# Start-up overlap and per-step reordering of the attention pipeline: double-buffered `parts_out`, first batch's query spreading shared with the scalar queue, reordered loads and Pool/SP steps

A Trainium2 kernel in raw Bass, reviewed for correctness before it was run.

## The reference

~~~python
import numpy as np
import jax
import jax.numpy as jnp
def _softmax(x, axis=-1):
    return jax.nn.softmax(x, axis=axis)
def _gelu(x):
    return jax.nn.gelu(x, approximate=True)
def _silu(x):
    return jax.nn.silu(x)
def _sigmoid(x):
    return jax.nn.sigmoid(x)
def _layernorm(x, axis=-1, eps=1e-05):
    m = jnp.mean(x, axis=axis, keepdims=True)
    v = jnp.var(x, axis=axis, keepdims=True)
    return (x - m) / jnp.sqrt(v + eps)
def _scatter_add(tgt, idx, src, axis=0):
    return tgt.at[idx].add(src)
def _segment_sum(src, seg, n):
    return jax.ops.segment_sum(src, seg, n)
kernel_name = 'mk_seq_preln_d1_jaxref_r8_f6f91c'
def setup_inputs(seed: int=0):
    np.random.seed(seed)
    _w = jnp.asarray
    def _L0_attn_setup():
        import jax, jax.numpy as jnp
        import numpy as np
        NUM_HEAD = 16
        D_Q = 64
        D_KV = 64
        ROPE_BASE = 10000.0
        def _cos_sin(seq_len, dim):
            pos = jnp.arange(seq_len, dtype=jnp.float32)[:, None]
            ids = jnp.arange(dim // 2, dtype=jnp.float32)
            theta = ROPE_BASE ** (-2.0 * ids) / (dim // 2)
            r = pos * theta[None, :]
            return (jnp.cos(r), jnp.sin(r))
        def _rope(x, cos, sin):
            b, s, d = x.shape
            xv = x.reshape(b, s, d // 2, 2)
            x0, x1 = (xv[..., 0], xv[..., 1])
            out = jnp.stack([x0 * cos - x1 * sin, x1 * cos + x0 * sin], axis=-1)
            return out.reshape(b, s, d)
        key = jax.random.key(seed)
        ks = jax.random.split(key, 10)
        d_model, d_q, d_kv = (128, D_Q, D_KV)
        b, s = (2, 256)
        w = lambda k, i, o: jax.random.normal(k, (i, o), dtype=jnp.float32) * 0.02
        return {'x': jax.random.normal(ks[0], (b, s, d_model), dtype=jnp.float32), 'Wd_q_w': w(ks[1], d_model, d_q), 'Wd_q_b': jnp.zeros((d_q,), jnp.float32), 'Wu_q_w': w(ks[2], d_q, d_model), 'Wu_q_b': jnp.zeros((d_model,), jnp.float32), 'Wq_r_w': w(ks[3], d_q, d_model), 'Wq_r_b': jnp.zeros((d_model,), jnp.float32), 'Wk_r_w': w(ks[4], d_model, d_model), 'Wk_r_b': jnp.zeros((d_model,), jnp.float32), 'Wd_kv_w': w(ks[5], d_model, d_kv), 'Wd_kv_b': jnp.zeros((d_kv,), jnp.float32), 'Wu_k_w': w(ks[6], d_kv, d_model), 'Wu_k_b': jnp.zeros((d_model,), jnp.float32), 'Wu_v_w': w(ks[7], d_kv, d_model), 'Wu_v_b': jnp.zeros((d_model,), jnp.float32), 'Wo_w': w(ks[8], d_model, d_model), 'Wo_b': jnp.zeros((d_model,), jnp.float32)}
    _L0_attn_in = _L0_attn_setup()
    def _L0_ffn_setup():
        import jax, jax.numpy as jnp
        import numpy as np
        B, S, D_MODEL, D_FF, N_EXPERTS, TOP_K = (4, 128, 128, 512, 24, 2)
        key = jax.random.key(seed)
        ks = jax.random.split(key, 7)
        sd = 1.0 / np.sqrt(D_MODEL)
        sf = 1.0 / np.sqrt(D_FF)
        return {'x': jax.random.normal(ks[0], (B, S, D_MODEL), jnp.float32), 'gate_w': jax.random.uniform(ks[1], (D_MODEL, N_EXPERTS), jnp.float32, -sd, sd), 'gate_b': jax.random.uniform(ks[2], (N_EXPERTS,), jnp.float32, -sd, sd), 'w1': jax.random.uniform(ks[3], (N_EXPERTS, D_MODEL, D_FF), jnp.float32, -sd, sd), 'b1': jax.random.uniform(ks[4], (N_EXPERTS, D_FF), jnp.float32, -sd, sd), 'w2': jax.random.uniform(ks[5], (N_EXPERTS, D_FF, D_MODEL), jnp.float32, -sf, sf), 'b2': jax.random.uniform(ks[6], (N_EXPERTS, D_MODEL), jnp.float32, -sf, sf)}
    _L0_ffn_in = _L0_ffn_setup()
    _d = {'L0_attn_x': _L0_attn_in['x'], 'L0_attn_Wd_q_w': _L0_attn_in['Wd_q_w'], 'L0_attn_Wd_q_b': _L0_attn_in['Wd_q_b'], 'L0_attn_Wu_q_w': _L0_attn_in['Wu_q_w'], 'L0_attn_Wu_q_b': _L0_attn_in['Wu_q_b'], 'L0_attn_Wq_r_w': _L0_attn_in['Wq_r_w'], 'L0_attn_Wq_r_b': _L0_attn_in['Wq_r_b'], 'L0_attn_Wk_r_w': _L0_attn_in['Wk_r_w'], 'L0_attn_Wk_r_b': _L0_attn_in['Wk_r_b'], 'L0_attn_Wd_kv_w': _L0_attn_in['Wd_kv_w'], 'L0_attn_Wd_kv_b': _L0_attn_in['Wd_kv_b'], 'L0_attn_Wu_k_w': _L0_attn_in['Wu_k_w'], 'L0_attn_Wu_k_b': _L0_attn_in['Wu_k_b'], 'L0_attn_Wu_v_w': _L0_attn_in['Wu_v_w'], 'L0_attn_Wu_v_b': _L0_attn_in['Wu_v_b'], 'L0_attn_Wo_w': _L0_attn_in['Wo_w'], 'L0_attn_Wo_b': _L0_attn_in['Wo_b'], 'L0_ffn_gate_w': _L0_ffn_in['gate_w'], 'L0_ffn_gate_b': _L0_ffn_in['gate_b'], 'L0_ffn_w1': _L0_ffn_in['w1'], 'L0_ffn_b1': _L0_ffn_in['b1'], 'L0_ffn_w2': _L0_ffn_in['w2'], 'L0_ffn_b2': _L0_ffn_in['b2']}
    _x0 = _d['L0_attn_x']
    _d['L0_attn_x'] = jax.random.normal(jax.random.fold_in(jax.random.key(seed), 1), (16, 256, 128), dtype=_x0.dtype)
    del _x0
    return _d
def reference(L0_attn_x, L0_attn_Wd_q_w, L0_attn_Wd_q_b, L0_attn_Wu_q_w, L0_attn_Wu_q_b, L0_attn_Wq_r_w, L0_attn_Wq_r_b, L0_attn_Wk_r_w, L0_attn_Wk_r_b, L0_attn_Wd_kv_w, L0_attn_Wd_kv_b, L0_attn_Wu_k_w, L0_attn_Wu_k_b, L0_attn_Wu_v_w, L0_attn_Wu_v_b, L0_attn_Wo_w, L0_attn_Wo_b, L0_ffn_gate_w, L0_ffn_gate_b, L0_ffn_w1, L0_ffn_b1, L0_ffn_w2, L0_ffn_b2):
    def _L0_attn_ref(x, Wd_q_w, Wd_q_b, Wu_q_w, Wu_q_b, Wq_r_w, Wq_r_b, Wk_r_w, Wk_r_b, Wd_kv_w, Wd_kv_b, Wu_k_w, Wu_k_b, Wu_v_w, Wu_v_b, Wo_w, Wo_b):
        import jax, jax.numpy as jnp
        import numpy as np
        NUM_HEAD = 16
        D_Q = 64
        D_KV = 64
        ROPE_BASE = 10000.0
        def _cos_sin(seq_len, dim):
            pos = jnp.arange(seq_len, dtype=jnp.float32)[:, None]
            ids = jnp.arange(dim // 2, dtype=jnp.float32)
            theta = ROPE_BASE ** (-2.0 * ids) / (dim // 2)
            r = pos * theta[None, :]
            return (jnp.cos(r), jnp.sin(r))
        def _rope(x, cos, sin):
            b, s, d = x.shape
            xv = x.reshape(b, s, d // 2, 2)
            x0, x1 = (xv[..., 0], xv[..., 1])
            out = jnp.stack([x0 * cos - x1 * sin, x1 * cos + x0 * sin], axis=-1)
            return out.reshape(b, s, d)
        b, s, d_model = x.shape
        h = NUM_HEAD
        hd = d_model // h
        scale = jnp.sqrt(jnp.float32(h + D_KV + D_Q))
        def heads(t):
            return t.reshape(b, s, h, hd).transpose(0, 2, 1, 3)
        cos, sin = _cos_sin(s, d_model)
        ct_q = x @ Wd_q_w + Wd_q_b
        qt_c = heads(ct_q @ Wu_q_w + Wu_q_b)
        qt_r = heads(_rope(ct_q @ Wq_r_w + Wq_r_b, cos, sin))
        query = qt_c + qt_r
        ct_kv = x @ Wd_kv_w + Wd_kv_b
        kt_c = heads(ct_kv @ Wu_k_w + Wu_k_b)
        kt_r = heads(_rope(x @ Wk_r_w + Wk_r_b, cos, sin))
        key = kt_c + kt_r
        value = heads(ct_kv @ Wu_v_w + Wu_v_b)
        attn = jnp.einsum('bhqd,bhkd->bhqk', query, key) / scale
        attn = jax.nn.softmax(attn, axis=-1)
        out = jnp.einsum('bhqk,bhkd->bhqd', attn, value)
        out = out.transpose(0, 2, 1, 3).reshape(b, s, d_model)
        return out @ Wo_w + Wo_b
    def _L0_ffn_ref(x, gate_w, gate_b, w1, b1, w2, b2):
        import jax, jax.numpy as jnp
        import numpy as np
        B, S, D_MODEL, D_FF, N_EXPERTS, TOP_K = (4, 128, 128, 512, 24, 2)
        b, s, d = x.shape
        xt = x.reshape(-1, d)
        t = xt.shape[0]
        scores = xt @ gate_w + gate_b
        topv, topi = jax.lax.top_k(scores, TOP_K)
        gates = jax.nn.softmax(topv, axis=-1)
        cw = jnp.zeros((t, N_EXPERTS), x.dtype).at[jnp.arange(t)[:, None], topi].add(gates)
        out = jnp.zeros_like(xt)
        for e in range(N_EXPERTS):
            h = jax.nn.gelu(xt @ w1[e] + b1[e], approximate=False)
            y = h @ w2[e] + b2[e]
            out = out + cw[:, e:e + 1] * y
        return out.reshape(b, s, d)
    x = L0_attn_x
    x = x + _L0_attn_ref(_layernorm(x, axis=-1), L0_attn_Wd_q_w, L0_attn_Wd_q_b, L0_attn_Wu_q_w, L0_attn_Wu_q_b, L0_attn_Wq_r_w, L0_attn_Wq_r_b, L0_attn_Wk_r_w, L0_attn_Wk_r_b, L0_attn_Wd_kv_w, L0_attn_Wd_kv_b, L0_attn_Wu_k_w, L0_attn_Wu_k_b, L0_attn_Wu_v_w, L0_attn_Wu_v_b, L0_attn_Wo_w, L0_attn_Wo_b)
    x = x + _L0_ffn_ref(_layernorm(x, axis=-1), L0_ffn_gate_w, L0_ffn_gate_b, L0_ffn_w1, L0_ffn_b1, L0_ffn_w2, L0_ffn_b2)
    return x
_drawn_inputs = setup_inputs
def setup_inputs(seed=0):
    import zlib
    import numpy as np
    out = dict(_drawn_inputs(seed))
    spreads = {'L0_attn_Wd_q_b': (0.0, 0.8),
     'L0_attn_Wu_q_b': (0.0, 0.8),
     'L0_attn_Wq_r_b': (0.0, 0.8),
     'L0_attn_Wk_r_b': (0.0, 0.8),
     'L0_attn_Wd_kv_b': (0.0, 0.768),
     'L0_attn_Wu_k_b': (0.0, 0.8),
     'L0_attn_Wu_v_b': (0.0, 0.1),
     'L0_attn_Wo_b': (0.0, 0.1)}
    factors = {'L0_attn_Wd_q_w': 8.0,
     'L0_attn_Wu_q_w': 8.0,
     'L0_attn_Wq_r_w': 8.0,
     'L0_attn_Wk_r_w': 8.0,
     'L0_attn_Wd_kv_w': 8.0,
     'L0_attn_Wu_k_w': 8.0,
     'L0_attn_Wu_v_w': 6.039,
     'L0_ffn_b1': 4.377,
     'L0_ffn_b2': 3.14}
    for name, (base, spread) in spreads.items():
        noise = np.random.default_rng([zlib.crc32(name.encode()), seed]).standard_normal(out[name].shape)
        drawn = base * np.exp(spread * noise) if base else spread * noise
        out[name] = jnp.asarray(drawn.astype(out[name].dtype))
    for name, factor in factors.items():
        out[name] = (out[name] * factor).astype(out[name].dtype)
    return out
~~~

## The kernel before

This version passed the check below.

Parts that the change does not touch are left out, as marked.

~~~python
from contextlib import ExitStack
import numpy as np
import concourse.bass as bass
from concourse import mybir
F32 = mybir.dt.float32
BF16 = mybir.dt.bfloat16
U32 = mybir.dt.uint32
I32 = mybir.dt.int32
ALU = mybir.AluOpType
ACT = mybir.ActivationFunctionType
AX = mybir.AxisListType
P = 128
NB, S, D = 16, 256, 128
H, HD = 16, 8
DQ = 64
NE, DF, TOPK = 24, 512, 2
FC = DF // P
QT = S // P
T = NB * S
NT = T // P
NG = 4
NQ = H // NG
NP = 3
VW = 32
KR = NP * NP * HD
SCALE = float(H + 2 * DQ) ** -0.5
EPS = 1e-5
REG = T + P
ROWW = D + 4
TILES = (TOPK * T + NE * (P - 1)) // P
UNROLL, SLOTS = 8, 8
TILES = -(-TILES // UNROLL) * UNROLL
CHUNK = 4
PADR = 16
EARLY = 24
assert (NB - 4) * S * TOPK - NE * (P - 1) >= EARLY * P and EARLY % UNROLL == 0
FIRST_PLAN, TAKEN, PADDED, PLAN = 13, 16, 20, 35
C_ID = 0
C_COS = C_ID + P
C_SIN = C_COS + S
C_TRI = C_SIN + S
C_ONE = C_TRI + P
C_EXP = C_ONE + P
C_BASE = C_EXP + NE
C_PART = C_BASE + NE
C_PAD = C_PART + 1
C_OWN = C_PAD + 1
C_STEP = C_OWN + 2 * NE
C_LATE = C_STEP + 2
NCONST = C_LATE + 1
W_D = 0
W_B = W_D + P
W_KR = W_B + 8
W_U = W_KR + 2 * P
W_O = W_U + 5 * P
W_G = W_O + P
W_B1 = W_G + NE
NW = W_B1 + NE * FC
R_O, R_G = 0, P
NR = R_G + NE
# ... lines 61 to 93 left out
def build(nc, x_in, w_in, r_in, b2_in, w1_in, w2_in, c_in, rows_in, out):
    with ExitStack() as ctx:
        def sb(name, shape, dt=F32):
            return ctx.enter_context(nc.sbuf_tensor(name, shape, dt))
        def ps(name, shape):
            return ctx.enter_context(nc.psum_tensor(name, shape, F32))
        def sem(name):
            return ctx.enter_context(nc.semaphore(name))
        dispatched = nc.dram_tensor("dispatched", ((NE + 1) * REG, ROWW), F32, kind="Internal").ap()
        weighed_out = nc.dram_tensor("weighed_out", (2, P, S), F32, kind="Internal").ap()
        inverse_out = nc.dram_tensor("inverse_out", (H, S), F32, kind="Internal").ap()
        parts_out = nc.dram_tensor("parts_out", (2, NP, D * S), BF16, kind="Internal").ap()
        results = nc.dram_tensor("results", (TOPK * T, D), F32, kind="Internal").ap()
        x_all = sb("x_all", [P, NT, D])
        consts = sb("consts", [P, NCONST])
        wts = sb("wts", [P, NW])
        brow = sb("brow", [P, NR])
        w1 = sb("w1", [P, NE, DF + D])
        w2 = sb("w2", [P, NE, FC, D])
        rows = sb("rows", [P, NT, TOPK], U32)
        top_all = sb("top_all", [P, NT, TOPK])
# ... lines 115 to 201 left out
        IN_USE = 2 * H * S // DF
        SPREAD = 16 * (NP + 1)
        HALF = H // 2
# ... lines 205 to 241 left out
        final = [sem(f"final{i}") for i in range(2)]
        def wait(eng, s, value):
            if isinstance(value, int) and value <= 0:
                return
            eng.wait_ge(s, value)
        def known_count(eng, value):
            return value if isinstance(value, int) else eng.compute_val(value)
        def wait_apart(eng, s, value):
            if isinstance(value, int):
                wait(eng, s, value)
                return
            value = known_count(eng, value)
            eng.wait_ge(ld_c, 16)
            eng.wait_ge(s, value)
        def pipeline(eng, step):
            for b in range(4):
                step(b, b % 2)
# ... lines 259 to 261 left out
            for b in range(NB - 4, NB):
                step(b, b % 2)
        def tile_pipeline(eng, step):
            turns, early = TILES // UNROLL, EARLY // UNROLL + 1
            for n in range(early * UNROLL):
# ... lines 267 to 277 left out
        class Tile:
            def __init__(self, turn, k, ahead):
                self.n = turn * UNROLL + (k + ahead)
                self.round, self.slot = turn * (UNROLL // SLOTS) + (k + ahead) // SLOTS, (k + ahead) % SLOTS
                self.pair = self.slot % 2
                self.real = not isinstance(self.n, int) or 0 <= self.n < TILES
        def expert_of(eng, tile):
            return eng.value_load(table[0:1, 0, bass.ds(tile.n, 1)], min_val=0, max_val=NE - 1)
        class Held:
            def __init__(self, b):
                known = isinstance(b, int)
                self.attend, self.lead, self.project, self.prepare = (not known or b + i < NB for i in range(4))
                self.weigh, self.mix, self.route, self.send = (not known or 0 <= b - i < NB for i in (1, 2, 3, 4))
        def leading(b, s, q):
            return (b, s, q + 3) if q < 1 else (b + 1, 1 - s, q - 1)
        def turning(b, s, q):
            return (b, s, q + 2) if q < 2 else (b + 1, 1 - s, q - 2)
        def leads(held, q):
            return held.attend if q < 1 else held.lead
        def turns(held, q):
            return held.attend if q < 2 else held.lead
        block = ctx.enter_context(nc.Block())
        @block.sync
        def _(sp):
            xv = x_in.rearrange("p (t d) -> p t d", t=NT)
            sp.dma_start(x_all[:, 0:QT, :], xv[:, 0:QT, :]).then_inc(ld_x0, 16)
            sp.dma_start(consts[:, C_ID:C_ID + P], c_in[:, C_ID:C_ID + P]).then_inc(ld_id, 16)
            sp.dma_start(wts[:, W_D:W_KR], w_in[:, W_D:W_KR]).then_inc(ld_wd, 16)
            sp.dma_start(x_all[:, QT:2 * QT, :], xv[:, QT:2 * QT, :]).then_inc(ld_x1, 16)
            sp.dma_start(wts[:, W_KR:W_O], w_in[:, W_KR:W_O]).then_inc(ld_w, 16)
            sp.dma_start(consts[:, C_COS:C_TRI], c_in[:, C_COS:C_TRI]).then_inc(ld_t, 16)
            sp.dma_start(x_all[:, 2 * QT:4 * QT, :], xv[:, 2 * QT:4 * QT, :]).then_inc(ld_x2, 16)
            sp.dma_start(wts[:, W_O:NW], w_in[:, W_O:NW]).then_inc(ld_wo, 16)
            sp.dma_start(consts[:, C_TRI:NCONST], c_in[:, C_TRI:NCONST]).then_inc(ld_c, 16)
            sp.dma_start(brow[:, :], r_in.partition_broadcast(P)).then_inc(ld_r, 16)
            sp.dma_start(x_all[:, 4 * QT:NT, :], xv[:, 4 * QT:NT, :]).then_inc(ld_x, 16)
            sp.dma_start(rows[:, :, :], rows_in.rearrange("p (t k) -> p t k", t=NT)).then_inc(ld_x, 16)
            w1v = w1_in.rearrange("p (e f) -> p e f", e=NE)
            w2v = w2_in.rearrange("p (e c d) -> p e c d", e=NE, c=FC)
            def store_parts(m):
                done, read = known_count(sp, m + 1), known_count(sp, m * SPREAD)
                wait(sp, part3_done, done)
                for half in range(2):
                    wait(sp, spread_in[half], read)
                sp.dma_start(parts_out.rearrange("z i (p s) -> p (z i) s", s=S),
                             qkp[:, :, :, :].rearrange("p z i s -> p (z i) s")).then_inc(stored_parts, 16)
            def spread_rows(m, s, half):
                stores, scored = known_count(sp, (m + 1) * 16), known_count(sp, (m - 2) * H + (half + 1) * HALF)
                wait(sp, stored_parts, stores)
                wait(sp, s2_full, scored)
                q, k = parts_out[0], parts_out[1]
                w = NP * HD
                hs = slice(half * HALF, (half + 1) * HALF)
                fs = slice(half * HALF * S, (half + 1) * HALF * S)
                sp.dma_start(krows[s][0:KR, hs, :],
                             k.rearrange("i (d f) -> (i d) f", d=HD)[:, None, fs].broadcast_to([NP * HD, NP, HALF * S])
                             ).then_inc(spread_in[half], 16)
                for i in range(NP):
                    sp.dma_start(qrows[s][w * i:w * (i + 1), hs, :],
                                 q.rearrange("i (d f) -> d i f", d=HD)[:, :, fs]).then_inc(spread_in[half], 16)
            def add_maxima(m, s, j):
                turned = known_count(sp, m * NQ + (j + 1))
                wait(sp, mt_done, turned)
                sp.dma_start(qrows[s][KR:KR + NP, NG * j:NG * j + NG, :], mrow[j % 2][:, :]).then_inc(max_in[j], 16)
            def store_weighed(b):
                done, read = known_count(sp, b + 1), known_count(sp, b * 16)
                wait(sp, pv_done, done)
                wait(sp, nums_in, read)
                wait(sp, few_in, read)
                sp.dma_start(weighed_out.rearrange("r p s -> p r s"), weighed_sb[:, :, :]).then_inc(weighed_st, 16)
            def weighed_rows():
                return weighed_out.rearrange("r (c i x) s -> (r c i) (x s)", c=NG, i=2)
            def load_few(b):
                stores, stored_inv = known_count(sp, (b + 1) * 16), known_count(sp, b * 16)
                wait(sp, weighed_st, stores)
                wait(sp, inv_out, stored_inv)
                sp.dma_start(few[:, :], weighed_rows()[:, 0:S].rearrange("n (k w) -> n k w", k=HD)).then_inc(few_in, 16)
            def store_inverse(b):
                done, read = known_count(sp, b + 1), known_count(sp, b * 16)
                wait(sp, inv_st, done)
                wait(sp, sums_in, read)
                sp.dma_start(inverse_out.rearrange("n (k w) -> n k w", k=HD), few[:, :]).then_inc(inv_out, 16)
            def load_weighed(b):
                stores, used = known_count(sp, (b + 1) * 16), known_count(sp, b)
                wait(sp, weighed_st, stores)
                wait(sp, wo_full, used)
                sp.dma_start(outT[:, :], weighed_rows()[:, S:(HD + 1) * S]).then_inc(nums_in, 16)
                wait(sp, inv_out, stores)
                wait(sp, norm_st, used)
                sp.dma_start(sums[:, :], inverse_out[:, None, :].broadcast_to([H, HD, S])).then_inc(sums_in, 16)
            def step(b, s):
                held = Held(b)
                known = isinstance(b, int)
                if held.lead and not (known and b == 0):
                    spread_rows(b + 1, 1 - s, 1)
                if held.weigh:
                    store_weighed(b - 1)
                if known and b == NB - 1:
                    second_weights(0, 4, b * H)
                    second_weights(4, 8, b * H)
                if held.attend:
                    add_maxima(*turning(b, s, 0))
                if held.weigh:
                    load_few(b - 1)
                if held.project and not (known and b < 2):
                    e = (b - 2) * (NE // (NB - 4))
                    sp.dma_start(w1[:, bass.ds(e, NE // (NB - 4)), 0:DF], w1v[:, bass.ds(e, NE // (NB - 4)), :]).then_inc(ld_w1, 16)
                if known and b < 2:
                    e = slice(b * NE // 2, (b + 1) * NE // 2)
                    sp.dma_start(w1[:, e, DF:DF + D], b2_in.partition_broadcast(P).rearrange("p (e d) -> p e d", e=NE)[:, e, :]
                                 ).then_inc(ld_b2, 16)
                if known and NB - 4 <= b < NB:
                    n = (NE - IN_USE) // 4
                    e = IN_USE + n * (b - (NB - 4))
                    sp.dma_start(w2[:, e:e + n, :, :], w2v[:, e:e + n, :, :]).then_inc(ld_w2, 16)
                if held.attend:
                    add_maxima(*turning(b, s, 1))
                if held.weigh:
                    store_inverse(b - 1)
                if held.project:
                    store_parts(b + 2)
                if held.lead:
                    add_maxima(*turning(b, s, 2))
                if held.project:
                    spread_rows(b + 2, s, 0)
                if known and b == NB - 1:
                    second_weights(8, 10, NB * H - HALF)
                    second_weights(12, 14, NB * H - HALF)
                if held.lead:
                    add_maxima(*turning(b, s, 3))
                if held.weigh:
                    load_weighed(b - 1)
            def second_weights(first, last, scored):
                sp.wait_ge(s2_full, scored)
                sp.dma_start(w2[:, first:last, :, :], w2v[:, first:last, :, :]).then_inc(ld_w2, 16)
            def load_last(b):
                sp.wait_ge(weighed_st, (b + 1) * 16)
                sp.wait_ge(norm_st, b)
                sp.dma_start(sums[:, :], weighed_rows()[:, None, 0:S].broadcast_to([H, HD, S])).then_inc(sums_in, 16)
                sp.wait_ge(wo_full, b)
                sp.dma_start(outT[:, :], weighed_rows()[:, S:(HD + 1) * S]).then_inc(nums_in, 16)
            store_parts(0)
            sp.wait_ge(neg_st, 2)
            for half in range(2):
                spread_rows(0, 0, half)
            store_parts(1)
            add_maxima(0, 0, 0)
            sp.wait_ge(neg_st, 4)
            spread_rows(1, 1, 0)
            add_maxima(0, 0, 1)
            spread_rows(1, 1, 1)
            pipeline(sp, step)
            sp.wait_ge(table_done, 1)
            def finish_attention(n):
                if n == 1:
                    second_weights(10, 12, NB * H)
                    second_weights(14, 16, NB * H)
                elif n == 2:
                    store_weighed(NB - 1)
                elif n == 4:
# ... lines 438 to 443 left out
            def step(turn, k):
                t = Tile(turn, k, 0)
                if not t.real:
                    return
                if isinstance(t.n, int):
                    finish_attention(t.n)
                first = sp.value_load(table[0:1, 1, bass.ds(t.n, 1)], min_val=0, max_val=NE * REG)
# ... lines 451 to 465 left out
        def _(pe):
            def pass1(m, s, h):
                if h % HALF == 0:
                    wait(pe, spread_in[h // HALF], (m + 1) * SPREAD)
                wait(pe, max_done, m * H + (h - 1))
                for t in range(QT):
# ... lines 472 to 481 left out
            def pass2(b, s, h):
# ... lines 483 to 485 left out
                for t in range(QT):
                    mm = nc.tensor.matmul(s2[h % 2][:, t, :], krows[s][0:KR + NP, h, t * P:(t + 1) * P],
                                          qrows[s][0:KR + NP, h, :], start=True, stop=True)
                mm.then_inc(s2_full, 1)
            def weigh(b, s, j, t):
                r, i = divmod(j, 2)
                if j == 0 and t == 0:
                    wait(pe, v_done, b + 1)
                    wait(pe, pv_done, b)
                wait(pe, exp_done, b * H + NG * (j + 1))
                for c in range(NG):
                    mm = nc.tensor.matmul(pv[VW * c:VW * (c + 1), r, :], vm[s][:, t, (r * NG + c) * 2 + i, :],
                                          pr[j % 2][:, c, t, :],
                                          start=(i == 0 and t == 0), stop=(i == 1 and t == QT - 1), skip_group_check=True)
                mm.then_inc(pv_full, 2)
            def out_bias():
                pe.wait_ge(vst_done, 2)
                nc.tensor.matmul(pb[:, 0:D], sums[:, 0:D], wts[:, W_O:W_O + P], start=True, stop=True).then_inc(obias_full, 1)
            def x_turned(b, bank):
                wait(pe, xn_done, b + 1)
                if not isinstance(b, int) or b > 1:
                    wait(pe, vst_done, b)
                for t in range(QT):
                    mm = nc.tensor.transpose(bank[:, t * P:(t + 1) * P], xn[:, t, :], ident)
                mm.then_inc(xT_full, 1)
            def compress(b, bank):
                wait(pe, xT_done, b + 1)
                nc.tensor.matmul(bank[:, 0:S], wts[:, W_D:W_D + P], xnT[:, :], start=True, stop=True).then_inc(ct_full, 1)
            def rotary(b, turned, full, bank):
                wq = W_U + (1 + turned) * P
                wk = W_KR + turned * P
                nc.tensor.matmul(bank[:, 0:S], wts[:, wq:wq + P], ct[:, :], start=True, stop=True)
                nc.tensor.matmul(bank[:, S:2 * S], wts[:, wk:wk + P], xnT[:, :], start=True, stop=True).then_inc(full, 1)
            def keys(turned, bank):
                wk = W_KR + turned * P
                nc.tensor.matmul(bank[:, S:2 * S], wts[:, wk:wk + P], xnT[:, :], start=True, stop=True)
            def queries(turned, full, bank):
                wq = W_U + (1 + turned) * P
                nc.tensor.matmul(bank[:, 0:S], wts[:, wq:wq + P], ct[:, :], start=True, stop=True).then_inc(full, 1)
            def keep_warm(n):
                for _ in range(n):
                    nc.tensor.matmul(pv[:, 0, :], one16[:, :], one16[:, None, :].broadcast_to([P, S // P, P]), start=True, stop=True)
            def plain(b, bank):
                nc.tensor.matmul(bank[:, 0:S], wts[:, W_U:W_U + P], ct[:, :], start=True, stop=True)
                nc.tensor.matmul(bank[:, S:2 * S], wts[:, W_U + 3 * P:W_U + 4 * P], ct[:, :], start=True, stop=True).then_inc(qk_full, 1)
            def values(b, bank):
                for t in range(QT):
# ... lines 533 to 554 left out
            def rank(b):
                wait(pe, chosen_done, b + 1)
                wait(pe, x2_done, min(b + 2, NB) if isinstance(b, int) else b + 2)
                w = QT * NE
                nc.tensor.matmul(pa[:, 0:w], tri16[:, :], chosen[:, :, :].rearrange("p t e -> p (t e)"),
# ... lines 560 to 570 left out
            def step(b, s):
                held = Held(b)
                for h in range(H):
# ... lines 574 to 608 left out
                        elif h == 12:
                            x2_turned(b - 2, s)
                        elif h == 14:
                            gate(b - 2)
                    if held.route and h == 8:
                        rank(b - 3)
                    if isinstance(b, int) and b == NB - 1 and h == 14:
                        turn_plan(FIRST_PLAN, mturn, mt_done, NB * NQ)
            pe.wait_ge(set_v, 1)
            keep_warm(18)
            pe.wait_ge(ld_id, 16)
            x_turned(0, pb)
            keep_warm(3)
            pe.wait_ge(ld_wd, 16)
            compress(0, pb)
            pe.wait_ge(ld_w, 16)
            keys(0, lead_banks[0])
            keys(1, lead_banks[1])
            pe.wait_ge(ct_done, 1)
            queries(0, r1_full, lead_banks[0])
            queries(1, r2_full, lead_banks[1])
            plain(0, lead_banks[2])
            x_turned(1, pm)
            values(0, pb)
            keep_warm(3)
            compress(1, pm)
            keys(0, next_banks[0])
            keys(1, next_banks[1])
            pe.wait_ge(ct_done, 2)
            queries(0, r1_full, next_banks[0])
            queries(1, r2_full, next_banks[1])
            pe.wait_ge(r1_done, 1)
            plain(1, next_banks[2])
            values(1, pm)
            pe.wait_ge(ld_wo, 16)
            pe.wait_ge(bias_st, 5)
            pe.wait_ge(vst_done, 1)
            out_bias()
            keep_warm(14)
            pe.wait_ge(obias_st, 1)
            x_turned(2, pb)
            keep_warm(4)
            compress(2, pb)
            keep_warm(4)
            pe.wait_ge(ct_done, 3)
            rotary(2, 0, r1_full, pb)
# ... lines 655 to 657 left out
            for h in range(NG):
                pass1(0, 0, h)
                keep_warm(3)
            for j in range(2):
                for g in range(NG):
                    pass1(0, 0, NG * (j + 1) + g)
                    keep_warm(3)
                turn_max(0, 0, j)
            pe.wait_ge(qk_done, 2)
            pipeline(pe, step)
            last, s = NB - 1, (NB - 1) % 2
            for t in range(QT):
                weigh(last, s, NQ - 1, t)
            project_out(last - 1)
            pe.wait_ge(table_done, 1)
# ... lines 673 to 725 left out
        def _(act):
# ... lines 727 to 739 left out
            def first_part(b):
                wait(act, qk_done, b + 1)
                wait(act, stored_parts, b * 16)
                nc.scalar.copy(qkp[:, :, 0, :], qk[:, :].rearrange("p (z s) -> p z s", z=2)).then_inc(part1_done, 1)
            def second_part(b):
# ... lines 745 to 749 left out
            def take_ct(b, bank):
                wait(act, ct_full, b + 1)
                nc.scalar.activation(ct[:, :], bank[:, 0:S], ACT.Identity, bias=wts[:, W_B:W_B + 1]).then_inc(ct_done, 1)
            def take_weighted(b):
                wait(act, pv_full, (b + 1) * H)
                wait(act, weighed_st, b * 16)
                nc.scalar.copy(weighed_sb[:, :, :], pv[:, :, :]).then_inc(pv_done, 1)
            def take_values(b, bank):
                wait(act, v_full, b + 1)
                wait(act, v_done, b)
                nc.scalar.copy(vst[:, :, :], bank[:, 0:S].rearrange("p (t d) -> p t d", t=QT)).then_inc(vst_done, 1)
            def normalise_x(b, t):
                act.wait_ge(shift1_st, 2 * (b // 3) if isinstance(b, int) else 10)
                wait_apart(act, xT_full, b)
                last = nc.scalar.activation(xn[:, t, :], x_all[:, bass.ds(b * QT + t, 1), :].rearrange("p o d -> p (o d)"),
# ... lines 765 to 779 left out
            def step(b, s):
                held = Held(b)
                for h in range(H):
# ... lines 783 to 795 left out
                    if held.project:
                        if h == 5:
                            first_part(b + 2)
                        elif h == 6:
                            take_values(b + 2, pb)
                        elif h == 8:
                            second_part(b + 2)
                    if held.weigh and h == 2:
                        take_weighted(b - 1)
                    if held.mix:
# ... lines 806 to 811 left out
            take_xT(0, pb)
            act.wait_ge(ld_wd, 16)
            take_ct(0, pb)
            act.wait_ge(v_full, 1)
            take_xT(1, pm)
            take_values(0, pb)
            first_part(0)
            take_ct(1, pm)
            second_part(0)
            first_part(1)
            take_values(1, pm)
            second_part(1)
            take_xT(2, pb)
            take_ct(2, pb)
            act.wait_ge(ld_wo, 16)
            take_maxima(0, 0)
            take_maxima(0, 1)
            pipeline(act, step)
            last, s = NB - 1, (NB - 1) % 2
            take_weighted(last)
            act.wait_ge(ld_c, 16)
            nc.scalar.activation(warm[:, :], consts[:, C_ONE:C_ONE + 1], ACT.Gelu)
            act.wait_ge(table_done, 1)
            def finish_attention(n):
# ... lines 836 to 872 left out
        def _(dve):
            def maximum(m, s, j, g):
# ... lines 875 to 878 left out
                nc.vector.tensor_reduce(mx[j % 2][:, :, g], s1[h % 2][:, :, :], AX.X, ALU.max).then_inc(max_done, 1)
            def stats_x(first, last):
                for t in range(first, last):
                    nc.vector.bn_stats(st1[:, t, :], x_all[:, t, :]).then_inc(ln1_st, 1)
                dve.wait_ge(ln1_st, first + last)
                for t in range(first, last):
                    nc.vector.bn_aggr(mv1[:, t, :], st1[:, t, :]).then_inc(ln1_st, 1)
            def normalise_x(b):
                dve.wait_ge(rstd1_st, 2 * (b + 1))
                wait(dve, xT_full, b)
                for t in range(QT):
# ... lines 890 to 893 left out
            def take_rotary(b, full, turn, col, done, free, bank):
# ... lines 895 to 898 left out
                nc.vector.tensor_tensor(turn.rearrange("p (i s) -> p i s", i=2), bank[:, :].rearrange("p (i s) -> p i s", i=2),
                                        consts[:, None, col:col + S].broadcast_to([P, 2, S]), ALU.mult).then_inc(done, 1)
            def take_qk(b, bank):
                wait(dve, qk_full, b + 1)
# ... lines 903 to 944 left out
            TOP = 7
# ... lines 946 to 961 left out
            def mark(b):
                wait(dve, top_st, b * TOP + 6)
                nc.vector.tensor_tensor(oh[:, :, :], argf[:, :, :].rearrange("p t k -> p (t k)")[:, :, None].broadcast_to([P, QT * TOPK, NE]),
                                        consts[:, None, C_EXP:C_EXP + NE].broadcast_to([P, QT * TOPK, NE]), ALU.is_equal).then_inc(top_st, 1)
            def mark_tokens(b):
                wait(dve, top_st, (b + 1) * TOP)
# ... lines 968 to 970 left out
            POS = 3
# ... lines 972 to 1093 left out
                            place(b - 3, 1 - s)
            nc.vector.memset(one16[:, :], 1.0).then_inc(set_v, 1)
            nc.vector.memset(vm[0][:, :, :, :], 0.0).then_inc(set_v, 1)
            nc.vector.memset(vm[1][:, :, :, :], 0.0).then_inc(set_v, 1)
            nc.vector.memset(pay[0][:, :, :, D:ROWW], 0.0).then_inc(set_v, 1)
            nc.vector.memset(taken[:, NE:NE + 1], 0.0).then_inc(set_v, 1)
            nc.vector.memset(pay[1][:, :, :, D:ROWW], 0.0).then_inc(set_v, 1)
            dve.wait_ge(ld_x0, 16)
            stats_x(0, QT)
            dve.wait_ge(ld_x1, 16)
            stats_x(QT, 2 * QT)
            dve.wait_ge(set_v, 3)
            for i in range(2):
                nc.vector.memset(own_columns(i, 0, 1), 1.0).then_inc(set_v, 1)
            normalise_x(0)
            dve.wait_ge(ld_wd, 16)
            dve.wait_ge(ld_t, 16)
            for i in range(2):
                c = W_B + 1 + 3 * i
                nc.vector.tensor_scalar(biasqk[:, i, :], consts[:, C_COS:C_COS + S], wts[:, c + 1:c + 2], wts[:, c:c + 1],
                                        ALU.mult, ALU.add).then_inc(bias_st, 1)
            dve.wait_ge(bias_st, 2)
            for i in range(2):
                c = W_B + 1 + 3 * i
                nc.vector.scalar_tensor_tensor(biasqk[:, i, :], consts[:, C_SIN:C_SIN + S], wts[:, c + 2:c + 3],
                                               biasqk[:, i, :], ALU.mult, ALU.add).then_inc(bias_st, 1)
            nc.vector.tensor_copy(sums[:, 0:D], wts[:, W_B + 7:W_B + 8].broadcast_to([P, D])).then_inc(bias_st, 1)
            normalise_x(1)
            take_rotary(0, r1_full, turn1, C_COS, r1_done, True, lead_banks[0])
            take_rotary(0, r2_full, turn2, C_SIN, r2_done, False, lead_banks[1])
            mix(0, lead_banks[2])
            dve.wait_ge(ld_x2, 16)
            stats_x(2 * QT, 3 * QT)
            leave(0)
            take_rotary(1, r1_full, turn1, C_COS, r1_done, True, next_banks[0])
            third_part(0)
            take_rotary(1, r2_full, turn2, C_SIN, r2_done, False, next_banks[1])
            mix(1, next_banks[2])
            stats_x(3 * QT, 4 * QT)
            dve.wait_ge(ld_r, 16)
            dve.wait_ge(obias_full, 1)
            nc.vector.tensor_tensor(brow[:, R_O:R_O + D], pb[:, 0:D], brow[:, R_O:R_O + D], ALU.add).then_inc(obias_st, 1)
            leave(1)
            normalise_x(2)
            third_part(1)
            dve.wait_ge(ld_c, 16)
            nc.vector.tensor_copy(tri16[:, :], consts[:, C_TRI:C_TRI + P]).then_inc(set_v, 1)
            nc.vector.tensor_copy(rk[1][:, QT, :], consts[:, C_BASE:C_BASE + NE]).then_inc(rank_done, 1)
            for g in range(NG):
                maximum(0, 0, 0, g)
            take_rotary(2, r1_full, turn1, C_COS, r1_done, True, pb)
            dve.wait_ge(ld_x, 32)
            for j in range(1, NQ - 1):
# ... lines 1147 to 1159 left out
            def invert_part(b, i):
                dve.wait_ge(sums_in, (b + 1) * 16)
                half = sums[:, i * S // 2:(i + 1) * S // 2]
                nc.vector.reciprocal(half, half).then_inc(inv_all, 1)
            def late_counts(n):
                after = rk[s][:, QT, :]
# ... lines 1166 to 1300 left out
        def _(pool):
# ... lines 1302 to 1314 left out
            def deviation_x(first, last, before, shifted):
# ... lines 1316 to 1319 left out
                nc.gpsimd.tensor_tensor(shift1[:, first:last], mv1[:, first:last, 0], powers[:, 2, 0:last - first], ALU.mult).then_inc(shift1_st, 1)
                pool.wait_ge(rstd1_st, before + 2)
                pool.wait_ge(shift1_st, shifted + 1)
                nc.gpsimd.tensor_tensor(shift1[:, first:last], shift1[:, first:last], rstd1[:, first:last], ALU.mult).then_inc(shift1_st, 1)
            def split_maxima(m, j):
                x, xp, n = mx[j % 2][:, :, :], mxp[j % 2], m * NQ + j
                wait_apart(pool, max_done, m * H + NG * (j + 1))
# ... lines 1327 to 1333 left out
            def leave(b):
                wait(pool, part1_done, b + 1)
                wait(pool, part3_done, b)
                nc.gpsimd.tensor_tensor(rest[:, :].rearrange("p (z s) -> p z s", z=2), qk[:, :].rearrange("p (z s) -> p z s", z=2),
                                        qkp[:, :, 0, :], ALU.subtract).then_inc(rest_done, 1)
            def add_out_bias(b):
                wait_apart(pool, xn_done, b + 1)
                xs = x_all[:, bass.ds(b * QT, QT), :]
# ... lines 1342 to 1354 left out
            def give_values(b, s):
                wait_apart(pool, vst_done, b + 1)
                wait_apart(pool, pv_full, (b - 1) * H)
                nc.gpsimd.tensor_copy(own_columns(s, 1, HD),
# ... lines 1359 to 1371 left out
            def send_padding():
# ... lines 1373 to 1375 left out
                for i in range(2):
                    nc.gpsimd.indirect_dma_start(
                        windows, bass.IndirectOffsetOnAxis(ap=pad_rows[:, i:i + 1], axis=0),
                        padt.rearrange("p k w -> p (k w)"), None).then_inc(pads_out, 16)
            def make_padding():
# ... lines 1381 to 1384 left out
                nc.gpsimd.tensor_copy(padt[:, :, D].bitcast(U32),
                                      consts[:, C_PAD:C_PAD + 1].broadcast_to([P, PADR])).then_inc(pad_st, 1)
            def step(b, s):
                held = Held(b)
                if held.attend:
                    split_maxima(*turning(b, s, 0)[::2])
                if held.project:
                    sum_turns(b + 2)
                if held.lead:
                    give_values(b + 1, 1 - s)
                if held.send:
                    send(b - 4, s, 1)
                if held.attend:
                    split_maxima(*turning(b, s, 1)[::2])
                if held.project:
                    leave(b + 2)
                if held.mix:
                    deviation_rows(b - 2)
                if held.lead:
                    split_maxima(*turning(b, s, 2)[::2])
                if held.project:
                    third_part(b + 2)
                    add_out_bias(b + 2)
                if isinstance(b, int) and b < 4:
                    deviation_x((4 + 3 * b) * QT, (7 + 3 * b) * QT, 8 + 2 * b, 2 + 2 * b)
                if held.lead:
                    split_maxima(*turning(b, s, 3)[::2])
                if held.route:
                    send(b - 3, 1 - s, 0)
                if held.prepare:
                    add_biases(b + 3)
                if isinstance(b, int) and b == NB - 1:
                    make_padding()
            def minus_one(i, half):
                hs = slice(half * HALF, (half + 1) * HALF)
                nc.gpsimd.memset(spread[64:96, i, 1, hs, :].rearrange("p h s -> p (h s)"), -1.0).then_inc(neg_st, 1)
            nc.gpsimd.memset(powers[:, 0, :], -0.5).then_inc(set_p, 1)
            nc.gpsimd.memset(powers[:, 1, :], EPS).then_inc(set_p, 1)
            nc.gpsimd.memset(powers[:, 2, :], -1.0).then_inc(set_p, 1)
            pool.wait_ge(set_p, 3)
            minus_one(0, 0)
            pool.wait_ge(neg_st, 1)
            deviation_x(0, QT, 0, None)
            deviation_x(QT, 2 * QT, 2, None)
            pool.wait_ge(rstd1_st, 4)
            minus_one(0, 1)
            pool.wait_ge(neg_st, 2)
            pool.wait_ge(bias_st, 4)
            add_biases(0)
            pool.wait_ge(turn_st, 1)
            minus_one(1, 0)
            pool.wait_ge(neg_st, 3)
            deviation_x(2 * QT, 3 * QT, 4, None)
            add_biases(1)
            pool.wait_ge(set_v, 8)
            give_values(0, 0)
            pool.wait_ge(v_done, 1)
            minus_one(1, 1)
            pool.wait_ge(neg_st, 4)
            deviation_x(3 * QT, 4 * QT, 6, 0)
            pool.wait_ge(obias_st, 1)
            for m in range(2):
                add_out_bias(m)
            split_maxima(0, 0)
            add_biases(2)
            split_maxima(0, 1)
            pool.wait_ge(ld_x, 32)
            pipeline(pool, step)
# ... lines 1453 to 1487 left out
def kernel(**inputs):
# ... lines 1489 to 1514 left out
    aps = [nc.dram_tensor("in_" + k, v.shape, mybir.dt.from_np(v.dtype), kind="ExternalInput").ap() for k, v in arrays.items()]
    out = nc.dram_tensor("out", (P, NT * D), F32, kind="ExternalOutput").ap()
# ... lines 1517 to 1521 left out
~~~

## The change

The change shortens the start-up of the attention pipeline and evens out its steady steps. `parts_out` gets one copy per batch parity, so batch 1's parts can be stored while batch 0's are still being spread. The query half of batch 0's spread moves to ScalarE's DMA queue beside the key half on SP. Loads, statistics, memsets, `load_weighed`, `add_out_bias` and `deviation_rows` are moved to where their inputs are ready or their results are wanted sooner.

~~~diff
--- before.py
+++ after.py
@@ -101,9 +101,9 @@
             return ctx.enter_context(nc.semaphore(name))
         dispatched = nc.dram_tensor("dispatched", ((NE + 1) * REG, ROWW), F32, kind="Internal").ap()
         weighed_out = nc.dram_tensor("weighed_out", (2, P, S), F32, kind="Internal").ap()
         inverse_out = nc.dram_tensor("inverse_out", (H, S), F32, kind="Internal").ap()
-        parts_out = nc.dram_tensor("parts_out", (2, NP, D * S), BF16, kind="Internal").ap()
+        parts_out = nc.dram_tensor("parts_out", (2, 2, NP, D * S), BF16, kind="Internal").ap()
         results = nc.dram_tensor("results", (TOPK * T, D), F32, kind="Internal").ap()
         x_all = sb("x_all", [P, NT, D])
         consts = sb("consts", [P, NCONST])
         wts = sb("wts", [P, NW])
@@ -295,47 +295,53 @@
         def leads(held, q):
             return held.attend if q < 1 else held.lead
         def turns(held, q):
             return held.attend if q < 2 else held.lead
+        def spread_queries(eng, s, half):
+            w = NP * HD
+            hs = slice(half * HALF, (half + 1) * HALF)
+            fs = slice(half * HALF * S, (half + 1) * HALF * S)
+            for i in range(NP):
+                eng.dma_start(qrows[s][w * i:w * (i + 1), hs, :],
+                              parts_out[s, 0].rearrange("i (d f) -> d i f", d=HD)[:, :, fs]).then_inc(spread_in[half], 16)
         block = ctx.enter_context(nc.Block())
         @block.sync
         def _(sp):
             xv = x_in.rearrange("p (t d) -> p t d", t=NT)
             sp.dma_start(x_all[:, 0:QT, :], xv[:, 0:QT, :]).then_inc(ld_x0, 16)
             sp.dma_start(consts[:, C_ID:C_ID + P], c_in[:, C_ID:C_ID + P]).then_inc(ld_id, 16)
             sp.dma_start(wts[:, W_D:W_KR], w_in[:, W_D:W_KR]).then_inc(ld_wd, 16)
+            sp.dma_start(consts[:, C_COS:C_TRI], c_in[:, C_COS:C_TRI]).then_inc(ld_t, 16)
+            sp.dma_start(wts[:, W_KR:W_O], w_in[:, W_KR:W_O]).then_inc(ld_w, 16)
             sp.dma_start(x_all[:, QT:2 * QT, :], xv[:, QT:2 * QT, :]).then_inc(ld_x1, 16)
-            sp.dma_start(wts[:, W_KR:W_O], w_in[:, W_KR:W_O]).then_inc(ld_w, 16)
-            sp.dma_start(consts[:, C_COS:C_TRI], c_in[:, C_COS:C_TRI]).then_inc(ld_t, 16)
             sp.dma_start(x_all[:, 2 * QT:4 * QT, :], xv[:, 2 * QT:4 * QT, :]).then_inc(ld_x2, 16)
             sp.dma_start(wts[:, W_O:NW], w_in[:, W_O:NW]).then_inc(ld_wo, 16)
             sp.dma_start(consts[:, C_TRI:NCONST], c_in[:, C_TRI:NCONST]).then_inc(ld_c, 16)
             sp.dma_start(brow[:, :], r_in.partition_broadcast(P)).then_inc(ld_r, 16)
             sp.dma_start(x_all[:, 4 * QT:NT, :], xv[:, 4 * QT:NT, :]).then_inc(ld_x, 16)
             sp.dma_start(rows[:, :, :], rows_in.rearrange("p (t k) -> p t k", t=NT)).then_inc(ld_x, 16)
             w1v = w1_in.rearrange("p (e f) -> p e f", e=NE)
             w2v = w2_in.rearrange("p (e c d) -> p e c d", e=NE, c=FC)
-            def store_parts(m):
+            def store_parts(m, s):
                 done, read = known_count(sp, m + 1), known_count(sp, m * SPREAD)
                 wait(sp, part3_done, done)
-                for half in range(2):
-                    wait(sp, spread_in[half], read)
-                sp.dma_start(parts_out.rearrange("z i (p s) -> p (z i) s", s=S),
+                if not isinstance(m, int) or m > 1:
+                    for half in range(2):
+                        wait(sp, spread_in[half], read)
+                sp.dma_start(parts_out[s].rearrange("z i (p s) -> p (z i) s", s=S),
                              qkp[:, :, :, :].rearrange("p z i s -> p (z i) s")).then_inc(stored_parts, 16)
             def spread_rows(m, s, half):
                 stores, scored = known_count(sp, (m + 1) * 16), known_count(sp, (m - 2) * H + (half + 1) * HALF)
                 wait(sp, stored_parts, stores)
                 wait(sp, s2_full, scored)
-                q, k = parts_out[0], parts_out[1]
-                w = NP * HD
+                k = parts_out[s, 1]
                 hs = slice(half * HALF, (half + 1) * HALF)
                 fs = slice(half * HALF * S, (half + 1) * HALF * S)
                 sp.dma_start(krows[s][0:KR, hs, :],
                              k.rearrange("i (d f) -> (i d) f", d=HD)[:, None, fs].broadcast_to([NP * HD, NP, HALF * S])
                              ).then_inc(spread_in[half], 16)
-                for i in range(NP):
-                    sp.dma_start(qrows[s][w * i:w * (i + 1), hs, :],
-                                 q.rearrange("i (d f) -> d i f", d=HD)[:, :, fs]).then_inc(spread_in[half], 16)
+                if not isinstance(m, int) or m > 0:
+                    spread_queries(sp, s, half)
             def add_maxima(m, s, j):
                 turned = known_count(sp, m * NQ + (j + 1))
                 wait(sp, mt_done, turned)
                 sp.dma_start(qrows[s][KR:KR + NP, NG * j:NG * j + NG, :], mrow[j % 2][:, :]).then_inc(max_in[j], 16)
@@ -394,20 +400,20 @@
                     add_maxima(*turning(b, s, 1))
                 if held.weigh:
                     store_inverse(b - 1)
                 if held.project:
-                    store_parts(b + 2)
+                    store_parts(b + 2, s)
                 if held.lead:
                     add_maxima(*turning(b, s, 2))
-                if held.project:
-                    spread_rows(b + 2, s, 0)
+                if held.weigh:
+                    load_weighed(b - 1)
                 if known and b == NB - 1:
                     second_weights(8, 10, NB * H - HALF)
                     second_weights(12, 14, NB * H - HALF)
+                if held.project:
+                    spread_rows(b + 2, s, 0)
                 if held.lead:
                     add_maxima(*turning(b, s, 3))
-                if held.weigh:
-                    load_weighed(b - 1)
             def second_weights(first, last, scored):
                 sp.wait_ge(s2_full, scored)
                 sp.dma_start(w2[:, first:last, :, :], w2v[:, first:last, :, :]).then_inc(ld_w2, 16)
             def load_last(b):
@@ -415,17 +421,19 @@
                 sp.wait_ge(norm_st, b)
                 sp.dma_start(sums[:, :], weighed_rows()[:, None, 0:S].broadcast_to([H, HD, S])).then_inc(sums_in, 16)
                 sp.wait_ge(wo_full, b)
                 sp.dma_start(outT[:, :], weighed_rows()[:, S:(HD + 1) * S]).then_inc(nums_in, 16)
-            store_parts(0)
+            store_parts(0, 0)
             sp.wait_ge(neg_st, 2)
             for half in range(2):
                 spread_rows(0, 0, half)
-            store_parts(1)
+            store_parts(1, 1)
+            sp.wait_ge(neg_st, 4)
+            sp.wait_ge(spread_in[0], SPREAD)
+            spread_rows(1, 1, 0)
             add_maxima(0, 0, 0)
-            sp.wait_ge(neg_st, 4)
-            spread_rows(1, 1, 0)
             add_maxima(0, 0, 1)
+            sp.wait_ge(spread_in[1], SPREAD)
             spread_rows(1, 1, 1)
             pipeline(sp, step)
             sp.wait_ge(table_done, 1)
             def finish_attention(n):
@@ -498,9 +506,9 @@
                                           pr[j % 2][:, c, t, :],
                                           start=(i == 0 and t == 0), stop=(i == 1 and t == QT - 1), skip_group_check=True)
                 mm.then_inc(pv_full, 2)
             def out_bias():
-                pe.wait_ge(vst_done, 2)
+                pe.wait_ge(vst_done, 1)
                 nc.tensor.matmul(pb[:, 0:D], sums[:, 0:D], wts[:, W_O:W_O + P], start=True, stop=True).then_inc(obias_full, 1)
             def x_turned(b, bank):
                 wait(pe, xn_done, b + 1)
                 if not isinstance(b, int) or b > 1:
@@ -614,9 +622,9 @@
                         rank(b - 3)
                     if isinstance(b, int) and b == NB - 1 and h == 14:
                         turn_plan(FIRST_PLAN, mturn, mt_done, NB * NQ)
             pe.wait_ge(set_v, 1)
-            keep_warm(18)
+            keep_warm(20)
             pe.wait_ge(ld_id, 16)
             x_turned(0, pb)
             keep_warm(3)
             pe.wait_ge(ld_wd, 16)
@@ -641,9 +649,8 @@
             plain(1, next_banks[2])
             values(1, pm)
             pe.wait_ge(ld_wo, 16)
             pe.wait_ge(bias_st, 5)
-            pe.wait_ge(vst_done, 1)
             out_bias()
             keep_warm(14)
             pe.wait_ge(obias_st, 1)
             x_turned(2, pb)
@@ -817,10 +824,14 @@
             take_values(0, pb)
             first_part(0)
             take_ct(1, pm)
             second_part(0)
+            take_values(1, pm)
+            act.wait_ge(stored_parts, 16)
+            act.wait_ge(neg_st, 2)
+            spread_queries(act, 0, 0)
             first_part(1)
-            take_values(1, pm)
+            spread_queries(act, 0, 1)
             second_part(1)
             take_xT(2, pb)
             take_ct(2, pb)
             act.wait_ge(ld_wo, 16)
@@ -1099,10 +1110,8 @@
             nc.vector.memset(taken[:, NE:NE + 1], 0.0).then_inc(set_v, 1)
             nc.vector.memset(pay[1][:, :, :, D:ROWW], 0.0).then_inc(set_v, 1)
             dve.wait_ge(ld_x0, 16)
             stats_x(0, QT)
-            dve.wait_ge(ld_x1, 16)
-            stats_x(QT, 2 * QT)
             dve.wait_ge(set_v, 3)
             for i in range(2):
                 nc.vector.memset(own_columns(i, 0, 1), 1.0).then_inc(set_v, 1)
             normalise_x(0)
@@ -1117,8 +1126,10 @@
                 c = W_B + 1 + 3 * i
                 nc.vector.scalar_tensor_tensor(biasqk[:, i, :], consts[:, C_SIN:C_SIN + S], wts[:, c + 2:c + 3],
                                                biasqk[:, i, :], ALU.mult, ALU.add).then_inc(bias_st, 1)
             nc.vector.tensor_copy(sums[:, 0:D], wts[:, W_B + 7:W_B + 8].broadcast_to([P, D])).then_inc(bias_st, 1)
+            dve.wait_ge(ld_x1, 16)
+            stats_x(QT, 2 * QT)
             normalise_x(1)
             take_rotary(0, r1_full, turn1, C_COS, r1_done, True, lead_banks[0])
             take_rotary(0, r2_full, turn2, C_SIN, r2_done, False, lead_banks[1])
             mix(0, lead_banks[2])
@@ -1132,10 +1143,10 @@
             stats_x(3 * QT, 4 * QT)
             dve.wait_ge(ld_r, 16)
             dve.wait_ge(obias_full, 1)
             nc.vector.tensor_tensor(brow[:, R_O:R_O + D], pb[:, 0:D], brow[:, R_O:R_O + D], ALU.add).then_inc(obias_st, 1)
+            normalise_x(2)
             leave(1)
-            normalise_x(2)
             third_part(1)
             dve.wait_ge(ld_c, 16)
             nc.vector.tensor_copy(tri16[:, :], consts[:, C_TRI:C_TRI + P]).then_inc(set_v, 1)
             nc.vector.tensor_copy(rk[1][:, QT, :], consts[:, C_BASE:C_BASE + NE]).then_inc(rank_done, 1)
@@ -1397,15 +1408,15 @@
                 if held.attend:
                     split_maxima(*turning(b, s, 1)[::2])
                 if held.project:
                     leave(b + 2)
+                    add_out_bias(b + 2)
+                if held.lead:
+                    split_maxima(*turning(b, s, 2)[::2])
                 if held.mix:
                     deviation_rows(b - 2)
-                if held.lead:
-                    split_maxima(*turning(b, s, 2)[::2])
                 if held.project:
                     third_part(b + 2)
-                    add_out_bias(b + 2)
                 if isinstance(b, int) and b < 4:
                     deviation_x((4 + 3 * b) * QT, (7 + 3 * b) * QT, 8 + 2 * b, 2 + 2 * b)
                 if held.lead:
                     split_maxima(*turning(b, s, 3)[::2])
@@ -1425,21 +1436,19 @@
             minus_one(0, 0)
             pool.wait_ge(neg_st, 1)
             deviation_x(0, QT, 0, None)
             deviation_x(QT, 2 * QT, 2, None)
-            pool.wait_ge(rstd1_st, 4)
-            minus_one(0, 1)
-            pool.wait_ge(neg_st, 2)
             pool.wait_ge(bias_st, 4)
             add_biases(0)
             pool.wait_ge(turn_st, 1)
-            minus_one(1, 0)
-            pool.wait_ge(neg_st, 3)
+            minus_one(0, 1)
+            pool.wait_ge(neg_st, 2)
             deviation_x(2 * QT, 3 * QT, 4, None)
             add_biases(1)
             pool.wait_ge(set_v, 8)
             give_values(0, 0)
             pool.wait_ge(v_done, 1)
+            minus_one(1, 0)
             minus_one(1, 1)
             pool.wait_ge(neg_st, 4)
             deviation_x(3 * QT, 4 * QT, 6, 0)
             pool.wait_ge(obias_st, 1)
~~~

## The check

The check is the build for the chip, then a run in the instruction-level simulator with its race detector on. The run must end, and the outputs must be finite and agree with the reference within bounds. The ways it can end:

A. it passes
B. a data race: two accesses to the same memory (SBUF, PSUM or DRAM) that nothing orders, a PSUM bank conflict among them
C. a semaphore race: a wait that different increments can meet, or an increment or clear that is not ordered with a wait and can change what the wait sees
D. deadlock or hang: instructions wait on each other for ever, whether the build finds the cycle, the simulator stops, or the run times out
E. NaN or inf turns up in an output or on the way
F. wrong values: finite, but they differ from the reference by more than the check allows
G. a read of memory that was never written or still holds another tile's data, or an access out of bounds
H. the build refuses the kernel: no space, an operand or instruction that the hardware rules do not allow, or a check of the builder such as low-precision accumulation
I. the chip stops the program with an error

## The review, before the run

**`parts_out`.** Batch m uses slot m % 2.
- `store_parts(b + 2, s)`, `spread_rows(b + 1, 1 - s, 1)` and `spread_rows(b + 2, s, 0)` all pick the matching slot.
- `store_parts(1, 1)` skips the `spread_in` waits, but slot 1 has no reader yet.
- `store_parts(2, 0)` overwrites what ScalarE's DMAs read. It waits for both `spread_in` semaphores to reach 2·64, which includes those DMAs.
- `parts_out[s]` keeps the `(z i)` merge at stride D·S, so the shapes are as before.

**`spread_in` counts.** SPREAD is 16·4 = 64.
- For batch 0 each half gets 16 from SP (keys) and 3·16 from ScalarE, so 64 needs all four DMAs.
- Batch 1's increments could have filled that count early. `sp.wait_ge(spread_in[0], SPREAD)` and its twin for half 1 stand before them.
- Batch 2 comes after `store_parts(2, 0)` has seen 128. No wait can be met by a different set of increments.

**ScalarE's DMAs.** `act.wait_ge(stored_parts, 16)` orders the DRAM read after the store. Increment 32 cannot come early: `store_parts(1, 1)` needs `part3_done` 2, hence `second_part(1)`, which follows on ScalarE. `neg_st` 2 covers the memset on partitions 64:96. Pool itself waits for 2 before it starts slot 1's memsets, and SP waits for 4 before batch 1.

**Start-up deadlock.** ScalarE now does `take_values(1, pm)` before `first_part(1)`.
- It needs `v_done` 1, so Pool must pass `add_biases(0)`, `minus_one(0, 1)`, `deviation_x(2 * QT, ...)` and `add_biases(1)`.
- Those hang on DVE's `stats_x`, `take_rotary`, `mix(0)` and `leave(0)`, which need only `first_part(0)` and `take_ct(1, pm)`. Both come earlier on ScalarE.
- `third_part(0)` needs `second_part(0)`, also earlier. There is no cycle.
- `normalise_x(2)` ahead of `leave(1)` needs `rstd1_st` 6, which Pool reaches without `leave(1)`.

**Moved statistics.** `ln1_st` still reads 2, 4, 6, 8 in order. `normalise_x(0)` needs only `rstd1_st` 2 from the first pair. The second `deviation_x` waits for later DVE work that does not depend on it.

**PSUM.** `out_bias` now waits for `vst_done` 1. It writes `pb`, whose last reader is `take_values(0, pb)`, exactly increment 1. The dropped guarantee on `pm` returns in `x_turned(2, pb)`, which waits for `vst_done` 2. `obias_st` still implies DVE is past `mix(1)`, so the start-up banks are free before `pass1`.

**`load_weighed` earlier.** Its buffers are guarded by its own waits: `weighed_st`, `wo_full`, `inv_out`, `norm_st`. At step b it may block SP until `project_out(b - 2)`. What PE reads in step b from SP's DMAs of the same step (`spread_rows(b + 1, 1 - s, 1)` and maxima 2 and 3 of batch b) was issued earlier in the step. The delayed spread of b + 2 and maxima of b + 1 quarter 1 are first read in step b + 1. For batch 0, `weighed_st` transitively follows the `out_bias` read of `sums`.

**`add_out_bias` earlier.** It waits for `xn_done` b + 3, which the previous step's normalisation supplies. The raw statistics of those rows are older still.

**Least trust: `deviation_rows(b - 2)` after `split_maxima(*turning(b, s, 2)[::2])`.** Pool now first needs `max_done` (b + 1)·16 + 4, reached at head 7 of step b. If DVE or ScalarE consumed the second norm's deviation before that head, the two would wait on each other.
- Those step bodies are not shown.
- The old place already lay behind `leave(b + 2)`, hence behind ScalarE's head 5, and PE's `x2_turned(b - 2, s)` is at head 12.
- A consumer between heads 8 and 11 fits both orders. This is likely but not proven.

**Rest.** Load order does not matter, since the reordered loads have separate semaphores. `keep_warm` touches only `pv`. Numerics do not change. HWDGE may be issued from ScalarE, as the Trainium skill's "DMA: Bandwidth & Descriptors" page says.

Chances: A 80%, B 6%, C 4%, D 6%, E 0.5%, F 1%, G 1%, H 1%, I 0.5%.

Forecast: A

## The result

The version passed the check. It also gave the right result on a Trainium2 chip.

## An earlier try

An earlier version of this change failed with a semaphore race:

~~~text
SemaphoreRace: SP (I-75) increments semaphore 146:spread_in0 from 64 to 80 and is not ordered after PE (I-1479)'s wait for it >= 64, which can be met by SP (I-68) (incremented it to 16), Activation (I-5871) (incremented it to 32), Activation (I-5872) (incremented it to 48), Activation (I-5873) (incremented it to 64) and also by Activation (I-5871) (incremented it to 32), Activation (I-5872) (incremented it to 48), Activation (I-5873) (incremented it to 64) and this update: on hardware the wait may pass after either.
~~~

From that version to this one:

~~~diff
--- before.py
+++ after.py
@@ -422,21 +422,23 @@
                 sp.dma_start(sums[:, :], weighed_rows()[:, None, 0:S].broadcast_to([H, HD, S])).then_inc(sums_in, 16)
                 sp.wait_ge(wo_full, b)
                 sp.dma_start(outT[:, :], weighed_rows()[:, S:(HD + 1) * S]).then_inc(nums_in, 16)
             store_parts(0, 0)
             sp.wait_ge(neg_st, 2)
             for half in range(2):
                 spread_rows(0, 0, half)
             store_parts(1, 1)
             sp.wait_ge(neg_st, 4)
+            sp.wait_ge(spread_in[0], SPREAD)
             spread_rows(1, 1, 0)
             add_maxima(0, 0, 0)
             add_maxima(0, 0, 1)
+            sp.wait_ge(spread_in[1], SPREAD)
             spread_rows(1, 1, 1)
             pipeline(sp, step)
             sp.wait_ge(table_done, 1)
             def finish_attention(n):
                 if n == 1:
                     second_weights(10, 12, NB * H)
                     second_weights(14, 16, NB * H)
                 elif n == 2:
                     store_weighed(NB - 1)
~~~

## Which parts matter

Each of these was run through the same check:

- the change without its part at lines 502 to 822 (from `pe.wait_ge(vst_done, 2)`) of the kernel before: deadlocked ("DeadlockException: Deadlock detected! / simulate(): machine quiescent with 56 timeline(s) still parked — deadlock: /   core 0 I-11410: parked on SemWait { wait: SyncWait { sync_type: semaphore, id: 121, ant_name: Some("max_done"), wait_mode: sem_ge_imm, wait_value: Some(4), wait_reg: None }, receive_overhead_ns: 35 }")

## Why

**Batch 0's `spread_in` count.** SPREAD is 16·(NP + 1) = 64: one key DMA and three query DMAs per half. In batch 0 the key DMA comes from SP's `spread_rows(0, 0, half)`, and the three query DMAs come from ScalarE's `spread_queries(act, 0, half)`. PE reads after `wait(pe, spread_in[h // HALF], (m + 1) * SPREAD)`, which is 64 for m = 0.

The old `store_parts(1)` waited for `spread_in` ≥ 64 on both halves, so batch 1's spread could not begin earlier. With a slot of `parts_out` per batch parity, the new code skips that wait through `if not isinstance(m, int) or m > 1:`. The store no longer needs it, but it also kept batch 1's increments out of batch 0's count.

The earlier try lost that second service. The tool shows PE's wait for 64 being met by ScalarE's three increments plus an SP increment, without SP's I-68. The key rows might then not have landed. `sp.wait_ge(spread_in[0], SPREAD)` before `spread_rows(1, 1, 0)` restores the order: 64 cannot be reached without all four DMAs, and nothing else adds to that semaphore until SP has seen it. With this wait and its twin added, the check passes.

From batch 2 on, `store_parts(m, s)` waits for m·64 on both halves before `spread_rows(m, ...)` is issued, so the argument repeats.

**The twin for half 1.** The report names only `spread_in0`. In the earlier try `add_maxima(0, 0, 1)`, which waits for `mt_done` 2, already stood before `spread_rows(1, 1, 1)`. PE's `turn_max(0, 0, 1)` follows `pass1` of head 8, which waits for `spread_in[1]`. That may already have ordered half 1, but who increments `mt_done` is in lines left out. Dropping only the twin was not run.

**The queries moved to ScalarE.** SP skips them for batch 0 by `if not isinstance(m, int) or m > 0:`, so ScalarE must issue them. The run without the part at lines 502 to 822 takes those calls away and deadlocks.

In code order, SP issues both batch 0 key DMAs, then stops at `sp.wait_ge(spread_in[0], SPREAD)`, ahead of batch 1's spread. PE stops at `pass1(0, 0, 0)`. The count stays at 16, since the other 48 came from the removed calls. DVE's maxima then never arrive, and a wait for `max_done` ≥ 4 parks. That value fits Pool's `split_maxima(0, 0)`: 0·16 + 4·1 = 4. PE's `pass1(0, 0, 5)` also waits for 4, but lies behind head 0. The run removed several edits together, so it does not test each.

**ScalarE's DRAM read.** `act.wait_ge(stored_parts, 16)` puts the read after the first store. The second store needs `part3_done` 2, which by the names of the parts waits for ScalarE's later `second_part(1)` (the body of `third_part` is left out), so it should not supply the 16. Without the wait no line shown would order half 0's read after the store, while half 1's would still follow `first_part(1)`, which itself waits for `stored_parts` 16; not run. Slot 0 is next stored by `store_parts(2, 0)`, after 128 on both halves.

**`out_bias` and `pb`.** `pe.wait_ge(vst_done, 1)` follows ScalarE's `take_values(0, pb)`, the last start-up reader of `pb` shown before it. `x_turned(2, pb)` still waits for `vst_done` 2, so the guarantee about `pm` is only taken later.

**`neg_st`.** Pool passes `pool.wait_ge(neg_st, 2)` before it issues slot 1's two memsets, so a wait for 2 means slot 0's pair.

**Not settled.** The passing check covers the moved `load_weighed`, `add_out_bias` and `deviation_rows`, but no run isolates them. The consumer of `deviation_rows` is in lines left out.

## On a chip

This version gave the right result on a Trainium2 chip, but that shows a single outcome and not every order in which its DMAs may finish. The Trainium skill's page "DMA: Bandwidth & Descriptors" says that DMAs from SP and ScalarE share the same 16 engines, that completion is not first-in-first-out, and that only the full count proves that data has landed. In the waits printed, `spread_in` is waited for at multiples of 64, the full sum of the four DMAs of a half.

## The review in hindsight

The forecast of A was right. The deciding step was: "Batch 1's increments could have filled that count early. `sp.wait_ge(spread_in[0], SPREAD)` and its twin for half 1 stand before them." The earlier try without those lines failed in just that way for half 0. The review's count, "16 from SP (keys) and 3·16 from ScalarE, so 64 needs all four DMAs", also explains the deadlock of the run without ScalarE's part.

The review named both waits together. It did not ask whether half 1 was already ordered through `add_maxima(0, 0, 1)` and `mt_done`; the report named only `spread_in0`. This does not touch the forecast.

Its least-trusted place, `deviation_rows(b - 2)` after the third `split_maxima`, turned out not to deadlock. The review called the order likely but not proven and kept 6% for D, which suits a consumer that stands in left-out lines.

## What to carry to other kernels

When double-buffering lets a buffer-reuse wait go, list what else that wait ordered. Here it also kept the next batch's increments of a shared DMA semaphore out of the present batch's count, and the earlier try raced without it. For each wait on such a semaphore, ask whether a later DMA's increments can stand in for a missing earlier one. When DMAs move from one queue to another, add up the increments on both sides: in the run without ScalarE's part, one side alone left the count short and the kernel deadlocked.
